# A change to a kernel

A Trainium2 kernel in raw Bass. Each change is traced through the code before it is run; then its result is given, and at the end why.

## The inputs

From the reference program:

~~~python
kernel_name = 'mk_pixart_resid_d1_seqx_r2_b1ee68'
~~~

The reference program's inputs, by name, type and shape:

~~~text
x: float32 [4, 1024, 512]
ctx_1024: float32 [4, 64, 512]
condB_tau: float32 [4]
fside_BxS2_0: float32 [4, 64]
L0_xcond_Wq: float32 [512, 512]
L0_xcond_bq: float32 [512]
L0_xcond_Wk: float32 [512, 512]
L0_xcond_bk: float32 [512]
L0_xcond_Wv: float32 [512, 512]
L0_xcond_bv: float32 [512]
L0_xcond_Wo: float32 [512, 512]
L0_xcond_bo: float32 [512]
L0_ffn_gate_w: float32 [8, 512]
L0_ffn_up_w: float32 [8, 512, 512]
L0_ffn_up_b: float32 [8, 512]
L0_ffn_down_w: float32 [8, 512, 512]
L0_ffn_down_b: float32 [8, 512]
L0_ffn_sh_up_w: float32 [512, 512]
L0_ffn_sh_up_b: float32 [512]
L0_ffn_sh_down_w: float32 [512, 512]
L0_ffn_sh_down_b: float32 [512]
~~~

## The kernel

This version passes the check below. Parts that the changes do not touch are left out, as marked.

~~~python
from contextlib import ExitStack
import numpy as np
import concourse.bass as bass
from concourse import mybir
F32 = mybir.dt.float32
F16 = mybir.dt.float16
BF16 = mybir.dt.bfloat16
I32 = mybir.dt.int32
ALU = mybir.AluOpType
ACT = mybir.ActivationFunctionType
AX = mybir.AxisListType
P = 128
B, S, D, H, SK = 4, 1024, 512, 16, 64
DK = D // H
KB = D // P
TOKENS = B * S
TILES = TOKENS // P
TB = S // P
PAIRS = H // 2
QUADS = H // 4
VW = 2 * DK + 2
E = 8
PLACES = E + 1
# ... lines 24 to 26 left out
WSCALE = 16.0
EPS = 1e-5
# ... lines 29 to 32 left out
HI, LO = 0, 1
PRODUCTS = ((HI, HI), (HI, LO), (LO, HI))
def build_program(nc, x, ctxT, tau, delta, wqT, wkT, wvT, woT, bq, bk, bv, bo,
                  gateT, ffn_w, up_b, down_b, out, stop_after=None):
    ctx = ExitStack()
    with ctx:
        def sb(name, shape, dt=F32):
            return ctx.enter_context(nc.sbuf_tensor(name, shape, dt))
        def sem(name):
            return ctx.enter_context(nc.semaphore(name))
# ... lines 43 to 47 left out
        ARENA = 51620
        arena = sb("arena", [P, ARENA])
        small = sb("small", [P, 1300])
        cuts = {"small": 0}
# ... lines 52 to 56 left out
        def keep(words, dt=F32):
            return cut(small, "small", words, dt)
# ... lines 59 to 61 left out
        upb = keep(PLACES * KB)
# ... lines 63 to 66 left out
        gate = keep(2 * KB * E // 2, F16).rearrange("p (h k e) -> p h k e", h=2, k=KB)
        tau_k = keep(B)
        bq_c = keep(KB)
        bk_c = keep(KB)
        upb_raw = keep(PLACES * KB)
        stat1 = keep(2 * 6).rearrange("p (i c) -> p i c", i=2)
        mv1 = keep(2 * 2).rearrange("p (i c) -> p i c", i=2)
# ... lines 74 to 81 stand in the diff
        rstd2 = keep(1)
        rowmax = keep(2 * H).rearrange("p (i h) -> p i h", i=2)
        rden = keep(H)
        ones3 = keep(P // 2, BF16)[0:3, :]
        cuts["att"] = ATT0
        def att(words, dt=F32):
            return cut(arena, "att", words, dt)
        wq = att(KB * D, F16).rearrange("p (h k n) -> p h k n", h=2, k=KB)
        wo = att(KB * D, F16).rearrange("p (h k n) -> p h k n", h=2, k=KB)
        kblk = att(B * QUADS * 4 * SK).rearrange("p (b g n) -> p b g n", b=B, g=QUADS)
        vblk = att(3 * B * PAIRS * VW // 2, BF16).rearrange("p (s b r n) -> p s b r n", s=3, b=B, r=PAIRS)
        delta3 = att(B * SK // 2, BF16)[0:3, :].rearrange("p (b n) -> p b n", b=B)
        bo_b = att(D)
        xT = att(2 * KB * S // 2, F16).rearrange("p (h k t) -> p h k t", h=2, k=KB)
        qT = att(2 * KB * 4 * P).rearrange("p (i k t) -> p i k t", i=2, k=KB)
# ... lines 97 to 104 stand in the diff
        ohl = att(D, F16).rearrange("p (h n) -> p h n", h=2)
        oT = att(D, F16).rearrange("p (h k t) -> p h k t", h=2, k=KB)
        xrow = att(2 * XROW).rearrange("p (i n) -> p i n", i=2)
        xn2 = att(D)
        nT = att(D, F16).rearrange("p (h k t) -> p h k t", h=2, k=KB)
        wstage = att(2 * D).rearrange("p (i n) -> p i n", i=2)
        assert cuts["att"] <= ARENA, cuts["att"]
        cuts["pro"] = 0
        def pro(words, dt=F32):
            return cut(arena, "pro", words, dt)
        wk_f = pro(KB * D).rearrange("p (k n) -> p k n", k=KB)
        wv_f = pro(KB * D).rearrange("p (k n) -> p k n", k=KB)
        wq_f = pro(KB * D).rearrange("p (k n) -> p k n", k=KB)
        wo_f = pro(KB * D).rearrange("p (k n) -> p k n", k=KB)
        gate_f = pro(KB * E).rearrange("p (k e) -> p k e", k=KB)
        ctx_f = pro(KB * B * SK).rearrange("p (k b n) -> p k b n", k=KB, b=B)
        ctx_2 = pro(KB * B * 2 * SK).rearrange("p (k b d n) -> p k b d n", k=KB, b=B, d=2)
        k_f = pro(KB * B * SK).rearrange("p (k b n) -> p k b n", k=KB, b=B)
        v_f = pro(B * D).rearrange("p (b r n) -> p b r n", b=B, r=PAIRS)
        bv_b = pro(D)
        tau_b = pro(B)
# ... lines 126 to 131 stand in the diff
            return cut(arena, "ffn", words, dt)
        downb = ffn(PLACES * D).rearrange("p (e n) -> p e n", e=PLACES)
        NROW = 3
        RBUF = ROW + TOPK
        NSLOT = 6
        slots0 = cuts["ffn"]
# ... lines 138 to 156 left out
        psum = ctx.enter_context(nc.psum_tensor("psum", [P, 8, 512], F32))
# ... lines 158 to 161 left out
        gate_ps = psum[:, 4, VW:VW + E]
        turn_ps = psum[:, 6, :]
        turn16_ps = turn_ps.bitcast(F16).rearrange("p (h k t) -> p h k t", h=2, k=KB)
        proj_ps = psum[:, 7, :]
        eturn16_ps = [psum[:, 0 + i, :].bitcast(F16).rearrange("p (h k t) -> p h k t", h=2, k=KB) for i in range(2)]
        up_ps = [psum[:, 2 + i, :] for i in range(2)]
        down_ps = [psum[:, 4 + i, :] for i in range(2)]
# ... lines 169 to 181 stand in the diff
        ln1_guess, ln1_steps, ln2_guess, ln2_steps, ln1_log, ln2_log = (
            sem("ln1_guess"), sem("ln1_steps"), sem("ln2_guess"), sem("ln2_steps"), sem("ln1_log"), sem("ln2_log"))
        xhi_done, xlo_done, xturn_done, xT_ready = sem("xhi_done"), sem("xlo_done"), sem("xturn_done"), sem("xT_ready")
        q_mm, q_ready = sem("q_mm"), sem("q_ready")
        scores_done, max_done, sub_done, exp_done, plo_done = (
            sem("scores_done"), sem("max_done"), sem("sub_done"), sem("exp_done"), sem("plo_done"))
        pturn_done, pT_ready, att_done, rden_done, norm_done = (
            sem("pturn_done"), sem("pT_ready"), sem("att_done"), sem("rden_done"), sem("norm_done"))
        ohi_done, olo_done, oturn_done, oT_ready, proj_done = (
            sem("ohi_done"), sem("olo_done"), sem("oturn_done"), sem("oT_ready"), sem("proj_done"))
        xres_loaded = s2("xres_loaded")
        xres_biased, x1_done, ln2_stats, ln2_mv, ln2_rstd, ln2_done = (
            sem("xres_biased"), sem("x1_done"), sem("ln2_stats"), sem("ln2_mv"), sem("ln2_rstd"), sem("ln2_done"))
        nhi_done, nlo_done, nturn_done, nT_ready, gate_done, logits_ready = (
            sem("nhi_done"), sem("nlo_done"), sem("nturn_done"), sem("nT_ready"), sem("gate_done"), sem("logits_ready"))
        xrow_stored = s2("xrow_stored")
        wstage_loaded = s2("wstage_loaded")
        wst_hi, wst_split = sem("wst_hi"), sem("wst_split")
        passed = sem("passed")
        def settled(eng):
            eng.sem_inc(passed, 1)
        def tiled(b, c):
            return b * TB + c
# ... lines 205 to 221 left out
        def split_products(eng, dst, lhs, rhs):
            n = 0
            for k in range(KB):
                for a, c in PRODUCTS:
                    last = eng.matmul(dst, lhs(a, k), rhs(c, k), start=(n == 0), stop=(n == 3 * KB - 1))
                    n += 1
            return last
        def bcast_rows(ap, n):
            return ap.rearrange("(o n) -> o n", o=1).to_broadcast([n, ap.shape[0]])
# ... lines 231 to 255 stand in the diff
                            sp.wait_ge(x1_done, tiled(b, t))
                            sp.dma_start(xres[:, (t + 1) % 2, :],
                                         x[bass.ds(tiled(b, t + 1), 1)].rearrange("o p n -> p (o n)")
                                         ).then_inc(xres_loaded[(t + 1) % 2], 16)
                            sp.wait_ge(wst_split, tiled(b, t))
                            c = (t + 1) % TB
                            sp.dma_start(wstage[:, (t + 1) % 2, :],
# ... lines 263 to 269 stand in the diff
                            sp.dma_start(xrows[bass.ds(tiled(b, t - 1), 1)].rearrange("o p n -> p (o n)"),
                                         xrow[:, (t - 1) % 2, :]).then_inc(xrow_stored[(t - 1) % 2], 16)
                batches(sp, batch)
# ... lines 273 to 276 left out
            def _(act):
                def guess(i, count, mv, root, mv_done, log_done, done):
                    act.wait_ge(mv_done, count)
                    y = root[:, i, 0:1]
                    act.activation(y, mv, ACT.Ln, bias=eps_c).then_inc(log_done, 1)
                    act.wait_ge(log_done, count)
                    act.activation(y, y, ACT.Exp, scale=-0.5).then_inc(done, 1)
                def guess_1(i, count):
                    guess(i, count, mv1[:, i, 1:2], root1, ln1_mv, ln1_log, ln1_guess)
# ... lines 286 to 288 left out
                act.dma_start(tau_b, bcast_rows(tau, P)).then_inc(small_loaded, 16)
                act.dma_start(delta_f[0:3, :], bcast_rows(delta, 3)).then_inc(small_loaded, 16)
                act.dma_start(bq_c, bq).then_inc(small_loaded, 16)
                act.dma_start(bk_c, bk).then_inc(small_loaded, 16)
                act.dma_start(upb_raw, up_b).then_inc(small_loaded, 16)
                act.dma_start(gate_f, gateT.rearrange("(k p) e -> p k e", p=P)).then_inc(small_loaded, 16)
                act.dma_start(bv_b, bcast_rows(bv, P)).then_inc(small_loaded, 16)
# ... lines 296 to 312 stand in the diff
                        act.wait_ge(q_mm, q_count)
                    c = m % TB
                    act.activation(xT[:, :, :, c * P:(c + 1) * P], turn16_ps, ACT.Copy).then_inc(xT_ready, 1)
                def q_out(q, count, s_count=None):
# ... lines 317 to 319 left out
                    act.activation(qT[:, (q // KB) % 2, q % KB, :], proj_ps, ACT.Identity,
                                   bias=bq_c[:, q % KB:q % KB + 1], scale=1.0 / WSCALE).then_inc(q_ready, 1)
                def exps(i, count, pt_count=None):
                    act.wait_ge(sub_done, count)
                    if pt_count is not None:
# ... lines 325 to 344 stand in the diff
                for q in range(KB + 1):
                    q_out(q, q + 1)
# ... lines 347 to 357 stand in the diff
                            act.wait_ge(att_done, tiled(b, t))
                            act.activation(pT, probT_ps, ACT.Copy).then_inc(pT_ready, 1)
                        if there(first, last, t - 2):
                            act.wait_ge(nturn_done, tiled(b, t - 1))
                            act.activation(nT, turn16_ps, ACT.Copy).then_inc(nT_ready, 1)
# ... lines 363 to 368 left out
                        if there(first, last, t):
                            act.wait_ge(wstage_loaded[t % 2], b * 64 + 16 * (t // 2 + 1))
                            w = weights[:, bass.ds(b, 1), t // KB, HI, t % KB, :].rearrange("p o n -> p (o n)")
                            act.activation(w, wstage[:, t % 2, :], ACT.Copy, scale=WSCALE).then_inc(wst_hi, 1)
                        q = t + KB + 1
                        if there(first, last, q):
                            q_out(q, tiled(b, q + 1), tiled(b, 4 * (q // KB) - 4))
                        if there(first, last, t - 1):
# ... lines 377 to 384 stand in the diff
                        if there(first, last, t - 2):
# ... lines 386 to 392 stand in the diff
            def _(pool):
                pool.memset(ident, 0.0).then_inc(id0, 1)
                pool.wait_ge(id0, 1)
                pool.affine_select(out=ident, in_=ident, compare_op=ALU.not_equal, fill=1.0, base=0,
                                   pattern=[[-1, P]], channel_multiplier=1).then_inc(id_ready, 1)
                pool.iota(zero_row[:, D:D + 1].bitcast(I32), pattern=[[0, 1]], base=TOKENS,
# ... lines 399 to 424 stand in the diff
                            pool.tensor_tensor(xres[:, t % 2, :], xres[:, t % 2, :], bo_b, ALU.add
                                               ).then_inc(xres_biased, 1)
                        if there(first, last, t + 1):
                            p_lo((t + 1) % 2, tiled(b, t + 2))
                        if there(first, last, t - 1):
# ... lines 430 to 436 stand in the diff
            def _(dve):
                dve.memset(zero_row[:, 0:D], 0.0).then_inc(consts_ready, 1)
                dve.memset(zero_row[:, D + 1:], 0.0).then_inc(consts_ready, 1)
                dve.memset(ones3, 1.0).then_inc(consts_ready, 1)
                dve.memset(eps_c, EPS).then_inc(consts_ready, 1)
# ... lines 442 to 448 stand in the diff
                    y, u = root[:, i, 0:1], root[:, i, 1:2]
                    dve.wait_ge(guess_done, count)
                    dve.scalar_tensor_tensor(out=u, in0=var, scalar=EPS, in1=y, op0=ALU.add, op1=ALU.mult
                                             ).then_inc(steps_done, 1)
                    dve.wait_ge(steps_done, count * 2 - 1)
                    dve.tensor_scalar(u, u, y, -0.5, ALU.mult, ALU.mult).then_inc(steps_done, 1)
# ... lines 455 to 468 stand in the diff
                    dve.tensor_reduce(rowmax[:, i, :], s3, AX.X, ALU.max).then_inc(max_done, 1)
                    dve.wait_ge(max_done, count)
                    if lo_count is not None:
                        dve.wait_ge(plo_done, lo_count)
# ... lines 473 to 495 stand in the diff
                    step(dve.tensor_copy(delta_p[0:3], delta_f[0:3]))
                    step(dve.tensor_tensor(delta_f[0:3], delta_f[0:3], delta_p[0:3], ALU.subtract))
                    if i == 0:
                        step(dve.tensor_scalar(delta_s[0:3], delta_p[0:3], ident[0:3, 0:1], None, ALU.mult))
                    else:
                        step(dve.scalar_tensor_tensor(out=delta_s[0:3], in0=delta_p[0:3],
# ... lines 502 to 518 stand in the diff
                        ins = dve.tensor_tensor(
                            v_f[r, b, :, c], psum[r, 2 + b % 2, :].rearrange("p (r n) -> p r n", r=PAIRS)[:, :, c],
                            bv_b[r].rearrange("p (r n) -> p r n", r=PAIRS)[:, :, c], ALU.add)
                        if j == 1:
                            ins.then_inc(v_read, 1)
                    dve.wait_ge(v_read, b + 1)
                    for i in range(3):
                        ins = dve.tensor_copy(vblk[:, i, b, :, 0:2 * DK], v_f[:, b])
                        if i < 2:
# ... lines 528 to 541 stand in the diff
                        if there(first, last, t - 1):
                            i = (t - 1) % 2
# ... lines 544 to 547 left out
                            dve.scalar_tensor_tensor(out=x1, in0=proj_ps, scalar=1.0 / WSCALE, in1=xres[:, i, :],
                                                     op0=ALU.mult, op1=ALU.add).then_inc(x1_done, 1)
                            dve.wait_ge(x1_done, tiled(b, t))
                            dve.bn_stats(stat2, x1).then_inc(ln2_stats, 1)
                            dve.wait_ge(ln2_stats, tiled(b, t))
                            settled(dve)
                            dve.bn_aggr(mv2, stat2).then_inc(ln2_mv, 1)
                        if there(first, last, t):
                            dve.wait_ge(att_done, tiled(b, t + 1))
                            dve.reciprocal(rden.rearrange("p (r j) -> p r j", r=PAIRS),
                                           att_ps[:, :, 2 * DK:VW]).then_inc(rden_done, 1)
                            dve.wait_ge(rden_done, tiled(b, t + 1))
                            dve.tensor_tensor(att_o.rearrange("p (r j n) -> p r j n", r=PAIRS, j=2),
                                              att_ps[:, :, 0:2 * DK].rearrange("p r (j n) -> p r j n", j=2),
                                              rden.rearrange("p (r j) -> p r j", r=PAIRS).unsqueeze(3)
                                              .to_broadcast([P, PAIRS, 2, DK]), ALU.mult).then_inc(norm_done, 1)
                            dve.wait_ge(norm_done, tiled(b, t + 1))
                            dve.wait_ge(oturn_done, tiled(b, t))
                            dve.tensor_copy(ohl[:, HI, :], att_o).then_inc(ohi_done, 1)
                            dve.wait_ge(ohi_done, tiled(b, t + 1))
                            dve.tensor_tensor(ohl[:, LO, :], att_o, ohl[:, HI, :], ALU.subtract).then_inc(olo_done, 1)
                        if there(first, last, t - 1):
                            newton(rstd2, tiled(b, t), mv2[:, 1:2], root2, 0, ln2_guess, ln2_steps, ln2_rstd)
                            dve.wait_ge(ln2_rstd, tiled(b, t))
# ... lines 572 to 588 stand in the diff
                def scores(b, col, qi):
                    for a in range(2):
                        bank = scores_ps[:, a * 512:(a + 1) * 512]
                        for j in range(2):
                            g = 2 * a + j
                            pe.matmul(bank[:, j * 256:(j + 1) * 256], qT[:, qi, g, col:col + P],
                                      kblk[:, bass.ds(b, 1), g, :].rearrange("p o n -> p (o n)"),
# ... lines 596 to 599 left out
                def x_turn(m, count):
                    pe.wait_ge(xlo_done, count(1))
                    transposes(pe, turn16_ps, xhl[:, m % 2], KB).then_inc(xturn_done, 1)
                def project_q(q):
                    half = (q // KB) % 2
                    split_products(pe, proj_ps,
                                   lambda part, k: wq[:, part, k, (q % KB) * P:(q % KB + 1) * P],
# ... lines 607 to 633 stand in the diff
                        pe.wait_ge(q_ready, q)
                    project_q(q)
                pe.wait_ge(q_ready, KB)
                pe.wait_ge(kblk_ready, QUADS)
                pe.wait_ge(delta_ready, 1)
                pe.wait_ge(k_read, QUADS)
                scores(0, 0, 0)
# ... lines 641 to 646 stand in the diff
                            pe.wait_ge(plo_done, tiled(b, t + 1))
                            pe.wait_ge(pT_ready, tiled(b, t))
# ... lines 649 to 654 left out
                        if there(first, last, t - 1):
                            pe.wait_ge(oT_ready, tiled(b, t))
                            pe.wait_ge(q_ready, tiled(b, min(t + KB + 1, TB) if last else t + KB + 1))
                            split_products(pe, proj_ps, lambda part, k: oT[:, part, k, :],
                                           lambda part, k: wo[:, part, k, :]).then_inc(proj_done, 1)
# ... lines 660 to 690 left out
                        if there(first, last, t - 2):
                            pe.wait_ge(nT_ready, tiled(b, t - 1))
                            split_products(pe, gate_ps, lambda part, k: nT[:, part, k, :],
                                           lambda part, k: gate[:, part, k, :]).then_inc(gate_done, 1)
# ... lines 695 to 702 left out
        consts2, iotas_ready, picked, prefix_done, softmax_sub, softmax_exp, routed = (
            sem("consts2"), sem("iotas_ready"), sem("picked"), sem("prefix_done"), sem("softmax_sub"),
            sem("softmax_exp"), sem("routed"))
        pads_placed, pads_scattered = sem("pads_placed"), sem("pads_scattered")
        route_step, downb_loaded = sem("route_step"), sem("downb_loaded")
# ... lines 708 to 713 left out
        before = rt(1, P, F16).rearrange("p a c -> p (a c)")
# ... lines 715 to 717 left out
        first, second, places_f = rt(), rt(), rt()
# ... lines 719 to 724 left out
        used, count = used_count[:, 0, :], used_count[:, 1, :]
# ... lines 726 to 733 left out
        def stage_sems(tag):
            names = ("turned", "eT_ready", "up_done", "biased", "silu_done", "hhi_done", "hidden_split",
                     "down_done", "bias_ready", "y_done")
            return [sem(f"{tag}_{n}") for n in names]
# ... lines 738 to 757 left out
        def split_hidden(dve, j, silu_done, hhi_done, hidden_split, count):
            dve.wait_ge(silu_done, count)
            dve.tensor_copy(hhl[:, j, HI, :], hid).then_inc(hhi_done, 1)
            dve.wait_ge(hhi_done, count)
            dve.tensor_tensor(hhl[:, j, LO, :], hid, hhl[:, j, HI, :], ALU.subtract).then_inc(hidden_split, 1)
        TI = 6
        row_loaded = [sem(f"row_loaded{i}") for i in range(NROW)]
        x1_loaded = [sem(f"x1_loaded{i}") for i in range(NROW)]
        scattered = [sem(f"scattered{i}") for i in range(NROW)]
        (turned, eT_ready, up_done, biased, silu_done, hhi_done, hidden_split, down_done, x1_biased,
         y_done) = stage_sems("shared")
        meta_copied = sem("meta_copied")
        y_stored = s2("y_stored")
        estage_loaded = s2("estage_loaded")
        est_scaled, est_split = sem("est_scaled"), sem("est_split")
        CHUNKS = [[0, 1], [2], [3], [4, 5], [6], [7], [], []]
        NBODY2 = PLACES - EARLY
        with nc.Block() as block:
# ... lines 776 to 816 left out
            def _(act):
                def turned_out(i, count, up_count=None):
# ... lines 819 to 821 left out
                    act.activation(eT[:, i % 2], eturn16_ps[i % 2], ACT.Copy).then_inc(eT_ready, 1)
                def silu(i, count, split_count=None):
# ... lines 824 to 826 left out
                    act.activation(hid, pre[:, i % 2, :], ACT.Silu, scale=1.0 / WSCALE).then_inc(silu_done, 1)
# ... lines 828 to 830 left out
                act.activation(shifted, shifted, ACT.Exp).then_inc(softmax_exp, 1)
                silu(0, 1)
                def body(b, last):
                    for t in range(TI + 2 * last):
# ... lines 835 to 838 left out
                        for j in CHUNKS[t]:
# ... lines 840 to 842 left out
                            act.activation(estage[:, j % 2, :], estage[:, j % 2, :], ACT.Copy,
                                           scale=WSCALE).then_inc(est_scaled, 1)
                bodies(act, NBODY2, body)
            @block.gpsimd
            def _(pool):
# ... lines 848 to 877 left out
                def body(b, last):
                    tiles = TI + 2 * last
                    for t in range(tiles):
# ... lines 881 to 891 left out
                        for j in CHUNKS[t]:
# ... lines 893 to 895 left out
                            pool.tensor_tensor(w[LO], estage[:, j % 2, :], w[HI], ALU.subtract).then_inc(est_split, 1)
# ... lines 897 to 901 left out
            def _(dve):
                def bias(i, count, silu_count=None):
# ... lines 904 to 911 left out
                def step(instruction):
                    nonlocal steps
                    steps += 1
                    instruction.then_inc(route_step, 1)
                    dve.wait_ge(route_step, steps)
# ... lines 917 to 923 left out
                dve.tensor_tensor(shifted, logits, over_experts(top), ALU.subtract).then_inc(softmax_sub, 1)
# ... lines 925 to 938 left out
                dve.tensor_tensor(picks16, first, second, ALU.add).then_inc(picked, 1)
# ... lines 940 to 950 left out
                src = totals
                for n, shift in enumerate((1, 2, 4, 8, 16)):
                    dst = sums[n % 2]
                    step(dve.tensor_tensor(dst[:, shift:], src[:, shift:], src[:, :-shift], ALU.add))
                    step(dve.tensor_copy(dst[:, :shift], src[:, :shift]))
                    src = dst
# ... lines 957 to 961 left out
                for n, shift in enumerate((1, 2, 4)):
                    dst = ends[n % 2]
# ... lines 964 to 979 left out
                dve.tensor_scalar(slot_place, slot_sum, 1.0, float(E), ALU.add, ALU.min).then_inc(routed, 1)
# ... lines 981 to 985 left out
                dve.tensor_tensor(pad_pos, pad_sum, pad_f, ALU.add).then_inc(pads_placed, 1)
# ... lines 987 to 1003 left out
            def _(pe):
# ... lines 1005 to 1015 left out
                pe.matmul(psum[:, 7, 0:TILES * E], ones_m, flat, start=True, stop=True).then_inc(prefix_done, 1)
# ... lines 1017 to 1031 left out
        slot_loaded = [sem(f"slot_loaded{i}") for i in range(NSLOT)]
# ... lines 1033 to 1040 left out
        with nc.Block() as block:
# ... lines 1042 to 1057 left out
            def _(act):
                def turned_out(i, count, up_count=None):
# ... lines 1060 to 1062 left out
                    act.activation(eT[:, i % 2], eturn16_ps[i % 2], ACT.Copy).then_inc(eT_ready, 1)
                def silu(i, count, split_count=None):
# ... lines 1065 to 1067 left out
                    act.activation(hid, pre[:, i % 2, :], ACT.Silu, scale=1.0 / WSCALE).then_inc(silu_done, 1)
# ... lines 1069 to 1071 left out
                def body(b, last):
                    for t in range(slots_of(last)):
# ... lines 1074 to 1081 left out
                        act.activation(wbias, downb[:, bass.ds(place, 1), :].rearrange("p o n -> p (o n)"), ACT.Copy,
                                       scale=slots[:, t, bass.ds(D + place, 1)]).then_inc(bias_weighted, 1)
                bodies(act, BODIES, body)
            @block.gpsimd
            def _(pool):
                def body(b, last):
                    for t in range(slots_of(last)):
# ... lines 1089 to 1091 left out
                        pool.indirect_dma_start(
# ... lines 1093 to 1095 left out
                            in_=yout[:, t % 2, :], in_offset=None, compute_op=ALU.add).then_inc(added[t % 2], 16)
# ... lines 1097 to 1100 left out
            def _(dve):
                def bias(i, n, count, silu_count=None):
# ... lines 1103 to 1112 left out
                def body(b, last):
                    for t in range(slots_of(last)):
# ... lines 1115 to 1123 left out
                        dve.scalar_tensor_tensor(out=yout[:, t % 2, :], in0=down_ps[t % 2],
                                                 scalar=slots[:, t, bass.ds(D + E + place, 1)],
                                                 in1=wbias, op0=ALU.mult, op1=ALU.add).then_inc(y_done, 1)
# ... lines 1127 to 1186 left out
~~~

## The check

Each version is built for the chip and then run in the instruction-level simulator with its race detector on. The run must end, and the outputs must be finite and agree with the reference within bounds. A version can fail by a data race, a semaphore race, a deadlock, NaN or inf, wrong values, a read of memory that it has not written, or a refusal by the build. The simulator fills memory that was never written with NaN and refuses most reads of bytes that still belong to an earlier tile.

## Change 1, to the kernel above

~~~diff
--- before.py
+++ after.py
@@ -74,8 +74,6 @@
         rstd1 = keep(2)
         root1 = keep(2 * 2).rearrange("p (i c) -> p i c", i=2)
         root2 = keep(2).rearrange("p (i c) -> p i c", i=1)
-        var1 = keep(2)
-        var2 = keep(1)
         eps_c = keep(1)
         stat2 = keep(6)
         mv2 = keep(2)
@@ -97,8 +95,10 @@
         xin = att(2 * D).rearrange("p (i n) -> p i n", i=2)
         xn1 = att(2 * D).rearrange("p (i n) -> p i n", i=2)
         xhl = att(2 * D, F16).rearrange("p (i h n) -> p i h n", i=2, h=2)
+        x_first = arena[:, cuts["att"]:cuts["att"] + TB * D].rearrange("p (t n) -> p t n", t=TB)
         prob = att(2 * H * SK).rearrange("p (i n) -> p i n", i=2)
         phl = att(2 * H * SK, F16).rearrange("p (i h n) -> p i h n", i=2, h=2)
+        assert TB * D <= 4 * H * SK
         pT = att(H * SK, F16).rearrange("p (h r t) -> p h r t", h=2, r=PAIRS)
         xres = att(2 * D).rearrange("p (i n) -> p i n", i=2)
         att_o = att(D)
@@ -126,6 +126,11 @@
         delta_f = pro(B * SK)
         delta_p = pro(B * SK // 2, BF16)
         delta_s = pro(B * SK)
+        HALF = TB // 2
+        FIRST = TB + 1
+        stat0 = pro(FIRST * 6).rearrange("p (t c) -> p t c", t=FIRST)
+        mv0 = pro(FIRST * 2).rearrange("p (t c) -> p t c", t=FIRST)
+        root0 = pro(3 * FIRST).rearrange("p (c t) -> p c t", c=3)
         assert cuts["pro"] <= ATT0
         cuts["ffn"] = FFN0
         def ffn(words, dt=F32):
@@ -169,13 +174,18 @@
         def s2(name):
             return [sem(f"{name}0"), sem(f"{name}1")]
         id0, id_ready, consts_ready = sem("id0"), sem("id_ready"), sem("consts_ready")
+        v_loaded, wo_split = sem("v_loaded"), sem("wo_split")
         kv_loaded, q_loaded, misc_loaded, small_loaded, o_loaded = (
             sem("kv_loaded"), sem("q_loaded"), sem("misc_loaded"), sem("small_loaded"), sem("o_loaded"))
         ctx2_ready, k_mm, k_read, kblk_ready, v_mm, v_read = (
             sem("ctx2_ready"), sem("k_mm"), sem("k_read"), sem("kblk_ready"), sem("v_mm"), sem("v_read"))
-        vblk_ready, pro_dve, pro_act, w_scaled, w_split, tau_ready, delta_ready, pro_pe = (
-            sem("vblk_ready"), sem("pro_dve"), sem("pro_act"), sem("w_scaled"), sem("w_split"),
-            sem("tau_ready"), sem("delta_ready"), sem("pro_pe"))
+        vblk_ready, pro_dve, w_scaled, w_hi_ready, w_split, tau_ready, delta_ready, cleared = (
+            sem("vblk_ready"), sem("pro_dve"), sem("w_scaled"), sem("w_hi_ready"), sem("w_split"),
+            sem("tau_ready"), sem("delta_ready"), sem("cleared"))
+        first_loaded = s2("first_loaded")
+        first_stats, first_mv, first_log, first_guess, first_steps, first_rstd = (
+            sem("first_stats"), sem("first_mv"), sem("first_log"), sem("first_guess"), sem("first_steps"),
+            sem("first_rstd"))
         trash_zeroed = sem("trash_zeroed")
         xin_loaded = s2("xin_loaded")
         ln1_stats, ln1_mv, ln1_rstd, ln1_done = sem("ln1_stats"), sem("ln1_mv"), sem("ln1_rstd"), sem("ln1_done")
@@ -231,25 +241,26 @@
         with nc.Block() as block:
             @block.sync
             def _(sp):
-                sp.dma_start(xin[:, 0, :], x[0]).then_inc(xin_loaded[0], 16)
-                sp.dma_start(xin[:, 1, :], x[1]).then_inc(xin_loaded[1], 16)
-                sp.dma_start(wq_f, wqT.rearrange("(k p) n -> p k n", p=P)).then_inc(q_loaded, 16)
+                sp.dma_start(x_first[:, 0:HALF, :], x[0:HALF].rearrange("t p n -> p t n")).then_inc(first_loaded[0], 16)
                 sp.dma_start(ctx_f, ctxT.rearrange("(k p) (b n) -> p k b n", p=P, b=B)).then_inc(kv_loaded, 16)
                 sp.dma_start(wk_f, wkT.rearrange("(k p) n -> p k n", p=P)).then_inc(kv_loaded, 16)
-                sp.dma_start(wv_f, wvT.rearrange("(k p) n -> p k n", p=P)).then_inc(kv_loaded, 16)
+                sp.dma_start(x_first[:, HALF:, :], x[HALF:TB].rearrange("t p n -> p t n")).then_inc(first_loaded[1], 16)
+                sp.dma_start(xin[:, 0, :], x[TB]).then_inc(xin_loaded[0], 16)
+                sp.dma_start(wv_f, wvT.rearrange("(k p) n -> p k n", p=P)).then_inc(v_loaded, 16)
+                sp.dma_start(wq_f, wqT.rearrange("(k p) n -> p k n", p=P)).then_inc(q_loaded, 16)
                 sp.dma_start(wo_f, woT.rearrange("(k p) n -> p k n", p=P)).then_inc(o_loaded, 16)
-                for m in range(2, TB):
-                    sp.wait_ge(ln1_done, m - 1)
-                    sp.dma_start(xin[:, m % 2, :], x[m]).then_inc(xin_loaded[m % 2], 16)
+                sp.dma_start(xin[:, 1, :], x[TB + 1]).then_inc(xin_loaded[1], 16)
                 sp.dma_start(xres[:, 0, :], x[0]).then_inc(xres_loaded[0], 16)
                 sp.dma_start(wstage[:, 0, :], ffn_w[0, 0, 0:P, :]).then_inc(wstage_loaded[0], 16)
                 def load_x(b, c):
                     sp.wait_ge(ln1_done, tiled(b, c - 1))
-                    sp.dma_start(xin[:, c % 2, :], x[bass.ds(tiled(b, c), 1)].rearrange("o p n -> p (o n)")
+                    tile = tiled(b, c)
+                    if c == 2 * TB:
+                        tile = (b + 2) % B * TB
+                    sp.dma_start(xin[:, c % 2, :], x[bass.ds(tile, 1)].rearrange("o p n -> p (o n)")
                                  ).then_inc(xin_loaded[c % 2], 16)
                 def batch(b, first, last):
-                    if not last:
-                        load_x(b, TB)
+                    if not first and not last:
                         load_x(b, TB + 1)
                     for t in range(TB + last):
                         if there(first, last, t + 1):
@@ -263,7 +274,7 @@
                                          ffn_w[bass.ds(b + (t + 1) // TB, 1), c // KB,
                                                (c % KB) * P:(c % KB + 1) * P, :].rearrange("o p n -> p (o n)")
                                          ).then_inc(wstage_loaded[(t + 1) % 2], 16)
-                        if not last and t + 2 < TB:
+                        if not last and t + 2 <= TB:
                             load_x(b, TB + t + 2)
                         if there(first, last, t - 1):
                             sp.wait_ge(nlo_done, tiled(b, t))
@@ -296,17 +307,17 @@
                 act.dma_start(bo_b, bcast_rows(bo, P)).then_inc(small_loaded, 16)
                 act.wait_ge(consts_ready, 5)
                 act.dma_start(out[TOKENS:TOKENS + P, :], zero_row[:, 0:D]).then_inc(trash_zeroed, 16)
-                guess_1(0, 1)
-                guess_1(1, 2)
-                act.wait_ge(small_loaded, 128)
-                act.wait_ge(q_loaded, 16)
-                act.activation(wq[:, HI], wq_f, ACT.Copy, scale=WSCALE)
-                act.activation(wq_f, wq_f, ACT.Copy, scale=WSCALE).then_inc(w_scaled, 1)
+                act.wait_ge(first_mv, FIRST)
+                act.wait_ge(consts_ready, 5)
+                act.activation(root0[:, 0, :], mv0[:, :, 1], ACT.Ln, bias=eps_c).then_inc(first_log, 1)
+                act.wait_ge(first_log, 1)
+                act.activation(root0[:, 0, :], root0[:, 0, :], ACT.Exp, scale=-0.5).then_inc(first_guess, 1)
                 def x_hi(m, count):
                     act.wait_ge(ln1_done, count(1))
                     if m >= 2:
                         act.wait_ge(xturn_done, count(-1))
-                    act.activation(xhl[:, m % 2, HI, :], xn1[:, m % 2, :], ACT.Copy).then_inc(xhi_done, 1)
+                    src = x_first[:, m, :] if m < TB else xn1[:, m % 2, :]
+                    act.activation(xhl[:, m % 2, HI, :], src, ACT.Copy).then_inc(xhi_done, 1)
                 def x_turned(m, count, q_count=None):
                     act.wait_ge(xturn_done, count(1))
                     if q_count is not None:
@@ -325,20 +336,24 @@
                         act.wait_ge(pturn_done, pt_count)
                     act.activation(phl[:, i, HI, :], prob[:, i, :], ACT.Exp)
                     act.activation(prob[:, i, :], prob[:, i, :], ACT.Exp).then_inc(exp_done, 1)
-                x_hi(0, lambda c: 0 + c)
-                x_hi(1, lambda c: 1 + c)
-                act.activation(gate[:, HI], gate_f, ACT.Copy, scale=WSCALE)
-                act.activation(gate_f, gate_f, ACT.Copy, scale=WSCALE).then_inc(w_scaled, 1)
-                act.activation(upb, upb_raw, ACT.Copy, scale=WSCALE)
-                for g in range(KB):
+                def k_out(g):
                     act.wait_ge(k_mm, g + 1)
                     act.activation(k_f[:, g], psum[:, g % 2, 0:B * SK].rearrange("p (b n) -> p b n", b=B),
                                    ACT.Identity, bias=bk_c[:, g:g + 1]).then_inc(k_read, 1)
+                x_hi(0, lambda c: 0 + c)
+                x_hi(1, lambda c: 1 + c)
+                act.wait_ge(small_loaded, 128)
+                act.activation(gate[:, HI], gate_f, ACT.Copy, scale=WSCALE).then_inc(w_hi_ready, 1)
+                act.activation(upb, upb_raw, ACT.Copy, scale=WSCALE)
                 for m in range(TB):
+                    if m == KB:
+                        act.wait_ge(q_loaded, 16)
+                        act.activation(wq[:, HI], wq_f, ACT.Copy, scale=WSCALE).then_inc(w_hi_ready, 1)
                     x_turned(m, lambda c, m=m: m + c)
-                    if m + 2 < TB:
-                        guess_1(m % 2, m + 3)
+                    if m + 2 < FIRST:
                         x_hi(m + 2, lambda c, m=m: m + 2 + c)
+                    if m < KB:
+                        k_out(m)
                 act.wait_ge(o_loaded, 16)
                 act.activation(wo[:, HI], wo_f, ACT.Copy, scale=WSCALE)
                 act.activation(wo_f, wo_f, ACT.Copy, scale=WSCALE).then_inc(w_scaled, 1)
@@ -347,11 +362,9 @@
                 exps(0, 1)
                 act.wait_ge(vblk_ready, B)
                 act.wait_ge(kblk_ready, KB)
-                act.wait_ge(w_split, 3)
+                act.wait_ge(w_split, 2)
+                act.wait_ge(wo_split, 1)
                 def batch(b, first, last):
-                    if not last:
-                        guess_1(0, tiled(b, TB + 1))
-                        x_hi(TB, lambda c: tiled(b, TB + c))
                     for t in range(TB + 2 * last):
                         if there(first, last, t):
                             act.wait_ge(pturn_done, tiled(b, t + 1))
@@ -377,8 +390,8 @@
                             act.wait_ge(ln2_done, tiled(b, t))
                             act.activation(xrow[:, (t - 1) % 2, D:].bitcast(F16)[:, 0:D], xn2, ACT.Copy
                                            ).then_inc(nhi_done, 1)
-                        if not last and t + 1 < TB:
-                            guess_1((t + 1) % 2, tiled(b, TB + t + 2))
+                        if not last:
+                            guess_1((t + 1) % 2, tiled(b, t + 1))
                         if there(first, last, t):
                             act.wait_ge(oturn_done, tiled(b, t + 1))
                             act.activation(oT, turn16_ps, ACT.Copy).then_inc(oT_ready, 1)
@@ -386,7 +399,7 @@
                             act.wait_ge(gate_done, tiled(b, t - 1))
                             act.activation(logits[:, bass.ds(tiled(b, t - 2), 1), :].rearrange("p o e -> p (o e)"),
                                            gate_ps, ACT.Copy, scale=1.0 / WSCALE).then_inc(logits_ready, 1)
-                        if not last and t + 1 < TB:
+                        if not last:
                             x_hi(TB + t + 1, lambda c, t=t: tiled(b, TB + t + 1 + c))
                 batches(act, batch)
             @block.gpsimd
@@ -399,26 +412,22 @@
                           channel_multiplier=1).then_inc(consts_ready, 1)
                 def x_lo(m, count):
                     pool.wait_ge(xhi_done, count(1))
-                    pool.tensor_tensor(xhl[:, m % 2, LO, :], xn1[:, m % 2, :], xhl[:, m % 2, HI, :],
+                    src = x_first[:, m, :] if m < TB else xn1[:, m % 2, :]
+                    pool.tensor_tensor(xhl[:, m % 2, LO, :], src, xhl[:, m % 2, HI, :],
                                        ALU.subtract).then_inc(xlo_done, 1)
                 def p_lo(i, count):
                     pool.wait_ge(exp_done, count)
                     pool.tensor_tensor(phl[:, i, LO, :], prob[:, i, :], phl[:, i, HI, :],
                                        ALU.subtract).then_inc(plo_done, 1)
-                def w_lo(dst, src, hi, n):
-                    pool.wait_ge(w_scaled, n)
-                    pool.tensor_tensor(dst, src, hi, ALU.subtract).then_inc(w_split, 1)
-                w_lo(wq[:, LO], wq_f, wq[:, HI], 1)
-                x_lo(0, lambda c: 0 + c)
-                x_lo(1, lambda c: 1 + c)
-                w_lo(gate[:, LO], gate_f, gate[:, HI], 2)
-                for m in range(2, TB):
+                pool.memset(v_f, 0.0).then_inc(cleared, 1)
+                pool.memset(kblk, 0.0).then_inc(cleared, 1)
+                pool.wait_ge(cleared, 2)
+                for m in range(FIRST):
                     x_lo(m, lambda c, m=m: m + c)
-                w_lo(wo[:, LO], wo_f, wo[:, HI], 3)
+                pool.wait_ge(w_scaled, 1)
+                pool.tensor_tensor(wo[:, LO], wo_f, wo[:, HI], ALU.subtract).then_inc(wo_split, 1)
                 p_lo(0, 1)
                 def batch(b, first, last):
-                    if not last:
-                        x_lo(TB, lambda c: tiled(b, TB + c))
                     for t in range(TB + last):
                         if there(first, last, t):
                             pool.wait_ge(xres_loaded[t % 2], b * 64 + 16 * (t // 2 + 1))
@@ -430,7 +439,7 @@
                             pool.wait_ge(nhi_done, tiled(b, t))
                             hl = xrow[:, (t - 1) % 2, D:].bitcast(F16)
                             pool.tensor_tensor(hl[:, D:], xn2, hl[:, 0:D], ALU.subtract).then_inc(nlo_done, 1)
-                        if not last and t + 1 < TB:
+                        if not last:
                             x_lo(TB + t + 1, lambda c, t=t: tiled(b, TB + t + 1 + c))
                 batches(pool, batch)
             @block.vector
@@ -442,7 +451,7 @@
                 def stats1(m, count, loaded):
                     dve.wait_ge(xin_loaded[m % 2], loaded)
                     dve.bn_stats(stat1[:, m % 2, :], xin[:, m % 2, :]).then_inc(ln1_stats, 1)
-                    dve.wait_ge(ln1_stats, count(1))
+                    dve.wait_ge(ln1_stats, count)
                     settled(dve)
                     dve.bn_aggr(mv1[:, m % 2, :], stat1[:, m % 2, :]).then_inc(ln1_mv, 1)
                 def newton(dst, count, var, root, i, guess_done, steps_done, done):
@@ -455,14 +464,13 @@
                     dve.wait_ge(steps_done, count * 2)
                     dve.scalar_tensor_tensor(out=dst, in0=u, scalar=1.5, in1=y, op0=ALU.add, op1=ALU.mult
                                              ).then_inc(done, 1)
-                def norm1(m, count):
+                def norm1(m, count, tile):
                     i = m % 2
-                    newton(rstd1[:, i:i + 1], count(1), mv1[:, i, 1:2], root1, i, ln1_guess, ln1_steps, ln1_rstd)
-                    dve.wait_ge(ln1_rstd, count(1))
-                    if m >= 2:
-                        dve.wait_ge(xlo_done, count(-1))
-                    dve.tensor_scalar(xn1[:, m % 2, :], xin[:, m % 2, :], mv1[:, m % 2, 0:1],
-                                      rstd1[:, m % 2:m % 2 + 1], ALU.subtract, ALU.mult).then_inc(ln1_done, 1)
+                    newton(rstd1[:, i:i + 1], count, mv1[:, i, 1:2], root1, i, ln1_guess, ln1_steps, ln1_rstd)
+                    dve.wait_ge(ln1_rstd, count)
+                    dve.wait_ge(xlo_done, tile - 1)
+                    dve.tensor_scalar(xn1[:, i, :], xin[:, i, :], mv1[:, i, 0:1],
+                                      rstd1[:, i:i + 1], ALU.subtract, ALU.mult).then_inc(ln1_done, 1)
                 def max_sub(i, count, lo_count=None):
                     s3 = scores_ps.rearrange("p (h k) -> p h k", h=H)
                     dve.wait_ge(scores_done, count)
@@ -473,23 +481,43 @@
                     dve.tensor_tensor(prob[:, i, :].rearrange("p (h k) -> p h k", h=H), s3,
                                       rowmax[:, i, :].unsqueeze(2).to_broadcast([P, H, SK]),
                                       ALU.subtract).then_inc(sub_done, 1)
-                for m in range(2):
-                    stats1(m, lambda c, m=m: m + c, 16)
-                for m in range(2):
-                    norm1(m, lambda c, m=m: m + c)
+                def first_tile(m):
+                    return x_first[:, m, :] if m < TB else xin[:, 0, :]
+                for m in range(FIRST):
+                    if m % HALF == 0 and m < TB:
+                        dve.wait_ge(first_loaded[m // HALF], 16)
+                    elif m == TB:
+                        dve.wait_ge(xin_loaded[0], 16)
+                    dve.bn_stats(stat0[:, m, :], first_tile(m)).then_inc(first_stats, 1)
+                for m in range(FIRST):
+                    dve.wait_ge(first_stats, m + 1)
+                    dve.bn_aggr(mv0[:, m, :], stat0[:, m, :]).then_inc(first_mv, 1)
+                dve.wait_ge(first_guess, 1)
+                guess, term, root = root0[:, 0, :], root0[:, 1, :], root0[:, 2, :]
+                dve.scalar_tensor_tensor(out=term, in0=mv0[:, :, 1], scalar=EPS, in1=guess, op0=ALU.add, op1=ALU.mult
+                                         ).then_inc(first_steps, 1)
+                dve.wait_ge(first_steps, 1)
+                dve.tensor_tensor(term, term, guess, ALU.mult).then_inc(first_steps, 1)
+                dve.wait_ge(first_steps, 2)
+                dve.tensor_scalar(term, term, -0.5, 1.5, ALU.mult, ALU.add).then_inc(first_steps, 1)
+                dve.wait_ge(first_steps, 3)
+                dve.tensor_tensor(root, term, guess, ALU.mult).then_inc(first_rstd, 1)
+                dve.wait_ge(first_rstd, 1)
+                for m in range(FIRST):
+                    dst = x_first[:, m, :] if m < TB else xn1[:, 0, :]
+                    dve.tensor_scalar(dst, first_tile(m), mv0[:, m, 0:1], root[:, m:m + 1], ALU.subtract, ALU.mult
+                                      ).then_inc(ln1_done, 1)
                 steps = 0
                 def step(instruction):
                     nonlocal steps
                     steps += 1
                     instruction.then_inc(pro_dve, 1)
                     dve.wait_ge(pro_dve, steps)
-                step(dve.memset(kblk, 0.0))
-                step(dve.memset(v_f, 0.0))
                 step(dve.memset(vblk[:, :, :, :, 2 * DK:], 0.0))
                 step(dve.memset(vblk[0:SK, 0, :, :, 2 * DK], 1.0))
                 step(dve.memset(vblk[SK:P, 0, :, :, 2 * DK + 1], 1.0))
                 dve.wait_ge(small_loaded, 128)
-                step(dve.tensor_scalar(tau_k, tau_b, float(DK) ** -0.5, None, ALU.mult))
+                dve.tensor_scalar(tau_k, tau_b, float(DK) ** -0.5, None, ALU.mult).then_inc(tau_ready, 1)
                 dve.wait_ge(id_ready, 1)
                 step(dve.tensor_scalar(delta_f[0:3], delta_f[0:3], float(DK) ** -0.5, None, ALU.mult))
                 for i in range(3):
@@ -502,17 +530,26 @@
                                                       scalar=ident[0:3, i:i + 1], in1=delta_s[0:3],
                                                       op0=ALU.mult, op1=ALU.add))
                 dve.tensor_copy(delta3.rearrange("p b n -> p (b n)"), delta_s[0:3]).then_inc(delta_ready, 1)
-                dve.wait_ge(kv_loaded, 48)
+                dve.wait_ge(kv_loaded, 32)
                 for d in range(2):
                     dve.tensor_copy(ctx_2[:, :, :, d, :], ctx_f).then_inc(ctx2_ready, 1)
+                def w_lo(dst, src, hi, n):
+                    dve.wait_ge(w_hi_ready, n)
+                    dve.scalar_tensor_tensor(out=dst, in0=src, scalar=WSCALE, in1=hi, op0=ALU.mult, op1=ALU.subtract
+                                             ).then_inc(w_split, 1)
+                w_lo(gate[:, LO], gate_f, gate[:, HI], 1)
+                dve.wait_ge(cleared, 2)
+                dve.wait_ge(tau_ready, 1)
                 for g in range(QUADS):
                     dve.wait_ge(k_read, g + 1)
                     for j in range(4):
                         r = slice(j * DK, (j + 1) * DK)
-                        last = dve.tensor_tensor(kblk[r, :, g, j * SK:(j + 1) * SK], k_f[r, g],
-                                                 tau_k[r, :].unsqueeze(2).to_broadcast([DK, B, SK]), ALU.mult)
-                    last.then_inc(kblk_ready, 1)
+                        ins = dve.tensor_tensor(kblk[r, :, g, j * SK:(j + 1) * SK], k_f[r, g],
+                                                tau_k[r, :].unsqueeze(2).to_broadcast([DK, B, SK]), ALU.mult)
+                    ins.then_inc(kblk_ready, 1)
                 for b in range(B):
+                    if b == 2:
+                        w_lo(wq[:, LO], wq_f, wq[:, HI], 2)
                     dve.wait_ge(v_mm, b + 1)
                     for j in range(2):
                         r, c = slice(j * SK, (j + 1) * SK), slice(j * DK, (j + 1) * DK)
@@ -528,14 +565,9 @@
                             step(ins)
                             step(dve.tensor_tensor(v_f[:, b], v_f[:, b], vblk[:, i, b, :, 0:2 * DK], ALU.subtract))
                     ins.then_inc(vblk_ready, 1)
-                for m in range(2, TB):
-                    stats1(m, lambda c, m=m: m + c, 16 * (m // 2 + 1))
-                    norm1(m, lambda c, m=m: m + c)
+                dve.wait_ge(xlo_done, TB)
                 max_sub(0, 1)
                 def batch(b, first, last):
-                    if not last:
-                        stats1(TB, lambda c: tiled(b, TB + c), b * 64 + 64 + 16)
-                        norm1(TB, lambda c: tiled(b, TB + c))
                     for t in range(TB + last):
                         if there(first, last, t + 1):
                             max_sub((t + 1) % 2, tiled(b, t + 2), tiled(b, t))
@@ -572,17 +604,17 @@
                             if not (first and t == 1):
                                 dve.wait_ge(nlo_done, tiled(b, t - 1))
                             dve.tensor_scalar(xn2, x1, mv2[:, 0:1], rstd2, ALU.subtract, ALU.mult).then_inc(ln2_done, 1)
-                        if not last and t + 1 < TB:
-                            stats1(TB + t + 1, lambda c, t=t: tiled(b, TB + t + 1 + c),
-                                   b * 64 + 16 * ((TB + t + 1) // 2 + 1))
+                        if not last:
+                            m = TB + t + 1
+                            stats1(m, tiled(b, t + 1), b * 64 + 16 * ((m - TB) // 2 + 1))
                         if there(first, last, t):
                             dve.wait_ge(wst_hi, tiled(b, t + 1))
                             w = [weights[:, bass.ds(b, 1), t // KB, h, t % KB, :].rearrange("p o n -> p (o n)")
                                  for h in range(2)]
                             dve.scalar_tensor_tensor(out=w[LO], in0=wstage[:, t % 2, :], scalar=WSCALE, in1=w[HI],
                                                      op0=ALU.mult, op1=ALU.subtract).then_inc(wst_split, 1)
-                        if not last and t + 1 < TB:
-                            norm1(TB + t + 1, lambda c, t=t: tiled(b, TB + t + 1 + c))
+                        if not last:
+                            norm1(TB + t + 1, tiled(b, t + 1), tiled(b, TB + t + 1))
                 batches(dve, batch)
             @block.tensor
             def _(pe):
@@ -607,27 +639,34 @@
                                    lambda part, k: xT[:, part, k, half * 512:(half + 1) * 512]).then_inc(q_mm, 1)
                 pe.wait_ge(id_ready, 1)
                 pe.wait_ge(consts_ready, 5)
-                pe.wait_ge(kv_loaded, 48)
-                for g in range(QUADS):
+                def keys(g):
+                    if g == 0:
+                        pe.wait_ge(kv_loaded, 32)
                     if g >= 2:
                         pe.wait_ge(k_read, g - 1)
                     for k in range(KB):
-                        last = pe.matmul(psum[:, g % 2, 0:B * SK], wk_f[:, k, g * P:(g + 1) * P],
-                                         ctx_f[:, k].rearrange("p b n -> p (b n)"), start=(k == 0), stop=(k == KB - 1))
-                    last.then_inc(k_mm, 1)
-                pe.wait_ge(ctx2_ready, 2)
-                for b in range(B):
+                        ins = pe.matmul(psum[:, g % 2, 0:B * SK], wk_f[:, k, g * P:(g + 1) * P],
+                                        ctx_f[:, k].rearrange("p b n -> p (b n)"), start=(k == 0), stop=(k == KB - 1))
+                    ins.then_inc(k_mm, 1)
+                def values(b):
+                    if b == 0:
+                        pe.wait_ge(v_loaded, 16)
+                        pe.wait_ge(ctx2_ready, 2)
                     if b >= 2:
                         pe.wait_ge(v_read, b - 1)
                     for k in range(KB):
-                        last = pe.matmul(psum[:, 2 + b % 2, :], ctx_2[:, k, b].rearrange("p d n -> p (d n)"),
-                                         wv_f[:, k, :], start=(k == 0), stop=(k == KB - 1))
-                    last.then_inc(v_mm, 1)
+                        ins = pe.matmul(psum[:, 2 + b % 2, :], ctx_2[:, k, b].rearrange("p d n -> p (d n)"),
+                                        wv_f[:, k, :], start=(k == 0), stop=(k == KB - 1))
+                    ins.then_inc(v_mm, 1)
                 for m in range(TB):
                     if m >= 1:
                         pe.wait_ge(xT_ready, m)
                     x_turn(m, lambda c, m=m: m + c)
-                pe.wait_ge(w_split, 3)
+                    if m < KB:
+                        keys(m)
+                    else:
+                        values(m - KB)
+                pe.wait_ge(w_split, 2)
                 for q in range(KB + 1):
                     pe.wait_ge(xT_ready, 4 if q < KB else TB)
                     if q >= 1:
@@ -641,6 +680,7 @@
                 pe.wait_ge(vblk_ready, B)
                 pe.wait_ge(sub_done, 1)
                 scores(0, P, 0)
+                pe.wait_ge(wo_split, 1)
                 def batch(b, first, last):
                     for t in range(TB + 2 * last):
                         if there(first, last, t):
~~~

### Trace

1. Inventory, in diff order.
- `var1`, `var2` dropped from `small`.
- `x_first` overlays `prob` and `phl`, with an assert.
- `pro` gains `stat0`, `mv0`, `root0`.
- Semaphores: `v_loaded`, `wo_split`, `w_hi_ready`, `cleared`, `first_*` come; `pro_act`, `pro_pe` go.
- SP: x tiles 0..7 go to `x_first`, tiles 8 and 9 to `xin`. `load_x` wraps at `c == 2 * TB`, and the batch loads shift by one tile.
- ACT: one Ln/Exp over nine tiles, `x_hi` source choice, `k_out` interleaved, weight HI parts signalled by `w_hi_ready`, guess and x_hi also at t=7.
- Pool: memsets of `v_f` and `kblk`, nine `x_lo`, only `wo` LO left.
- DVE: batched LN1 prologue, new `w_lo`, waits on `cleared` and `tau_ready`, new counts for `stats1` and `norm1`.
- PE: `keys` and `values` between transposes, `w_split` 2, then `wo_split`.

2. Does the overlay fit? TB*D = 4096 words. `prob` is 2*16*64 = 2048 words and `phl` is 2048 words, laid end to end. The sum is 4096 and the assert holds with equality. The following `pT` is untouched.

3. Does `pro` still fit below ATT0? Old words: 4*2048 + 32 + 1024 + 2048 + 1024 + 2048 + 512 + 4 + 256 + 128 + 256 = 15524. The growth is 54 + 18 + 27 = 99, giving 15623 words (62492 bytes). ATT0 is in left-out lines, so this stays an open, small risk. `ARENA` and `small` do not grow.

4. When are the overlaid bytes reused? `max_sub(0, 1)` writes `prob[:,0]`, which is x_first tiles 0 and 1. DVE first has `dve.wait_ge(xlo_done, TB)`, i.e. 8. Each `x_lo(m)` waited for `xhi_done` m+1, so both the ACT and the Pool reads of tiles 0..7 are over. ACT's write to `phl[:,0,HI]` (tiles 4 and 5) waits for `sub_done` 1, which comes after that. The ninth tile sits in `xn1[:,0]`, outside the overlay. The wait of 8 rather than 9 is therefore enough.

5. DVE prologue. Bn_stats for m=0..3 follow `first_loaded[0]` 16, m=4..7 follow `first_loaded[1]` 16, and m=8 follows `xin_loaded[0]` 16. Each semaphore has one DMA in flight. Does bn_aggr read fresh statistics? `dve.wait_ge(first_stats, m + 1)` closes that. The existing stats1 also has `settled`; the Trainium skill does not say such an increment is needed, and its VectorE page says a semaphore makes a same-engine read after write safe.

6. Newton: ACT waits `first_mv` 9 and `consts_ready` 5, Ln then `first_log` 1, Exp then `first_guess` 1. DVE waits for that, which also covers every mv0 write. `term` becomes (v+eps)y, then times y, then -0.5*term+1.5, with waits 1, 2, 3 between; `root` follows with `first_rstd` 1. The algebra is y(1.5 - 0.5(v+eps)y²), as in `newton`. Shapes are [P,9] throughout. Scalars `mv0[:, m, 0:1]` and `root[:, m:m + 1]` are [P,1]. The normalisation is elementwise, for tiles 0..7 in place on the same addresses, and increments `ln1_done` to 9.

7. xhl rotation. `x_hi(m)` for m>=2 waits `xturn_done` m-1, the transpose of tile m-2. ACT at m=0 issues x_hi(2) after xturn 1; at m=6 it issues x_hi(8), after xturn 7. At m=7 it issues none. Pool's `x_lo(8)` waits `xhi_done` 9, supplied at m=6. No starvation.

8. Does interleaving create a cycle? PE at m: wait xT_ready m, wait xlo m+1, transpose, then keys(m) for m<4. ACT at m: xT copy, x_hi(m+2), k_out(m) on k_mm m+1. PE at m=1 needs xT_ready 1, already issued before k_out(0). keys(2) waits k_read 1 from ACT's m=0. `bk_c` was covered by `small_loaded` 128, eight DMAs. At m=4 PE waits `v_loaded` and `ctx2_ready` 2; DVE reaches the ctx_2 copies after small loads, id_ready and `kv_loaded` 32 (two DMAs, both required), none needing PE at m=4. values(2) at m=6 waits v_read 1. DVE before b=2 waits `w_hi_ready` 2, given by ACT at m=4 after `q_loaded`. values(3) needs v_read 2, from DVE's b=1, before that wait. The chain moves.

9. PSUM banks. Keys use 0 and 1, values 2 and 3, transposes 6, projections 7. Bank 0 is rewritten for g=2 after k_read 1, and bank 2 for b=2 after v_read 1. `scores(0,0,0)` comes after `pe.wait_ge(k_read, QUADS)`. The PSUM page makes two engines on one bank an error, but each reuse here has its wait.

10. Cleared buffers: Pool's two memsets increment `cleared`. DVE waits 2 before writing `kblk` slices and `v_f` quadrants. `tau_k` now increments `tau_ready`, waited before the multiply. An unordered zero-fill over data would fail here; the wait rules it out.

11. Weights. HI = fp16(16w) comes from ACT. DVE's new LO is w*16 - HI, from the unscaled fp32 source, equal to the removed form. Gate is w_split 1 and wq is 2; PE waits 2 before project_q. For wo, ACT scales `wo_f` in place only after writing HI, then Pool on `w_scaled` 1 gives `wo_split`; PE waits it before the batches. The operands are SBUF, starting at partition 0, hence legal in memory space and start partition.

12. Batch counts on `xin`. b=0,t=0: m=9 waits xin_loaded[1] at 16, the initial load of x[9]. t=1: m=10 waits 32, loaded at SP t=0. t=7: m=16 waits 16*(8//2+1) = 80; slot 0 loads are 8, 10, 12, 14, 16, five times 16 = 80. Next batch b=1: m=17 waits 64+16 = 80; slot 1 has 9, 11, 13, 15 = 64, plus c=17 from `if not first and not last` = 80. b=2,t=6: c=16 would be tile 32, and the wrap gives (2+2)%4*8 = 0, in range. Its result is never transposed.

13. `load_x` waits `ln1_done` tiled(b,c-1): c=10 waits 9, tile 8 normalised and slot 0 free; c=11 waits 10, tile 9 done. `norm1` waits `xlo_done` tile-1: m=9 waits 8, m=16 waits 15, each meaning tile m-2 was split. ACT's guess index (t+1)%2 equals m%2, and the count t+1 matches ln1_mv, which now excludes the first nine tiles. `ln1_steps` likewise starts from zero.

14. Last trips. At b=2,t=7 x_hi(16) waits xturn_done 31; transposes through tile 30 satisfy it. In the last batch the block's LN1 parts are all skipped, on all engines. At t=7 of b=0, DVE's stats1 precedes norm1, ACT's guess sits between, and SP's load was at t=6, so there is no cycle. PE's batch transpose lines are left out; their tile numbering was already tile TB+t consumed at trip t or later, and every tile is now ready earlier.

15. Removed names: `pro_act`, `pro_pe`, `var1`, `var2` have no printed use left. The net ten more semaphores leave the printed ones below the 256 on the core, of which some are reserved.

16. Weighing: no printed line yields an unordered access, an unmet wait or a wrong value. The riskiest new access is `x_first` under `prob`/`phl`, closed by `dve.wait_ge(xlo_done, TB)`. Remaining doubt lies in unseen ATT0 and the modulo on the loop value b. The forecast is a pass.

Verdict before the run: it passes the check (chance of passing: 87 in 100).

### Result

The version passed the check.

## Why change 1 passed

A near version failed with a semaphore race:

~~~text
SemaphoreRace: Pool (I-1399) increments semaphore 119:w_split from 2 to 3 and is not ordered after PE (I-3143)'s wait for it >= 2, which can be met by DVE (I-1767) (incremented it to 2) and also by this update: on hardware the wait may pass after either.
~~~

From that version to this one:

~~~diff
--- before.py
+++ after.py
@@ -175,5 +175,5 @@
             return [sem(f"{name}0"), sem(f"{name}1")]
         id0, id_ready, consts_ready = sem("id0"), sem("id_ready"), sem("consts_ready")
-        v_loaded = sem("v_loaded")
+        v_loaded, wo_split = sem("v_loaded"), sem("wo_split")
         kv_loaded, q_loaded, misc_loaded, small_loaded, o_loaded = (
             sem("kv_loaded"), sem("q_loaded"), sem("misc_loaded"), sem("small_loaded"), sem("o_loaded"))
@@ -363,5 +363,6 @@
                 act.wait_ge(vblk_ready, B)
                 act.wait_ge(kblk_ready, KB)
-                act.wait_ge(w_split, 3)
+                act.wait_ge(w_split, 2)
+                act.wait_ge(wo_split, 1)
                 def batch(b, first, last):
                     for t in range(TB + 2 * last):
@@ -425,5 +426,5 @@
                     x_lo(m, lambda c, m=m: m + c)
                 pool.wait_ge(w_scaled, 1)
-                pool.tensor_tensor(wo[:, LO], wo_f, wo[:, HI], ALU.subtract).then_inc(w_split, 1)
+                pool.tensor_tensor(wo[:, LO], wo_f, wo[:, HI], ALU.subtract).then_inc(wo_split, 1)
                 p_lo(0, 1)
                 def batch(b, first, last):
@@ -680,5 +681,5 @@
                 pe.wait_ge(sub_done, 1)
                 scores(0, P, 0)
-                pe.wait_ge(w_split, 3)
+                pe.wait_ge(wo_split, 1)
                 def batch(b, first, last):
                     for t in range(TB + 2 * last):
~~~

The easiest place to break was the weight-split count. In the kernel before the change, Pool made all three `w_split` increments in its own order, and the printed waits asked for the full 3. The change moves gate and `wq` to DVE, leaves `wo` on Pool, and lets PE start `project_q` on `pe.wait_ge(w_split, 2)`.

In the near version Pool's `wo` subtraction still incremented `w_split`. It waited only for `w_scaled` 1, which does not depend on DVE's `wq` split. Gate plus `wo` could therefore make 2 while `wq[:, LO]` was unwritten. The message names this: Pool takes `w_split` from 2 to 3, unordered after PE's wait for >= 2, which DVE's increment can also meet. The rule, that an increment which a wait does not count but which can also meet it must be ordered after the wait or after the increments that it counts, is the one the near version breaks: Pool's is ordered after neither.

Here `.then_inc(wo_split, 1)` leaves `w_split` to DVE alone, so 2 means gate and `wq`. PE and ACT wait for `wo_split` 1 separately.

The other large risk, `x_first` lying under `prob` and `phl`, is closed by `dve.wait_ge(xlo_done, TB)` before `max_sub(0, 1)`: each `x_lo` follows its `x_hi`, so all eight tiles are read by then.

On a chip. No chip run of this version is shown, and a pass in the simulator leaves that open.

The trace in hindsight. Steps 4 and 11 carry the pass. Step 11 gives the right counts, "Gate is w_split 1 and wq is 2", but does not ask whether Pool could supply one of those increments, the near version's fault.

Step 4 is false in "`phl[:,0,HI]` (tiles 4 and 5)": HI is 1024 fp16 values, 512 words, so tile 4 alone; the closing wait covers both. Step 14 is false in "every tile is now ready earlier": tile 9 is still split at the end of trip 0; the tiles moved forward are 8, 16 and 24.

Step 3 left `ATT0` open; the build settles that the space fits. Step 12's "never transposed" and step 14's PE numbering rested on left-out lines; the run raises no fault there.

To carry over. When part of a counted series of increments moves to another engine and a wait asks for less than the full count, check that only the intended increments can reach it, or give the remaining producer its own semaphore.
